# A change to a kernel

A Trainium2 kernel in Tile for eight cores. Each change is traced through the code before it is run; then its result is given, and at the end why.

## The inputs

From the reference program:

~~~python
kernel_name = 'mk_perceiver_d1_seqx_r4_73dd31'
~~~

The reference program's inputs, by name, type and shape, before any split over the cores:

~~~text
x: bfloat16 [1, 128, 512]
ctx_2048: bfloat16 [1, 12544, 512]
mask_BxS2_ff1: bfloat16 [1, 12544]
L0_xattn_Wq: bfloat16 [512, 512]
L0_xattn_bq: bfloat16 [512]
L0_xattn_Wk: bfloat16 [512, 512]
L0_xattn_bk: bfloat16 [512]
L0_xattn_Wv: bfloat16 [512, 512]
L0_xattn_bv: bfloat16 [512]
L0_xattn_Wqf: bfloat16 [64, 32]
L0_xattn_Wkf: bfloat16 [64, 32]
L0_xattn_Wo: bfloat16 [512, 512]
L0_xattn_bo: bfloat16 [512]
L0_attn_w_qkv: bfloat16 [1536, 512]
L0_attn_w_swiglu: bfloat16 [4096, 512]
L0_attn_w_out: bfloat16 [512, 2048]
L0_ffn_w_router: bfloat16 [2, 512]
L0_ffn_w_fc: bfloat16 [2, 2048, 512]
L0_ffn_w_proj: bfloat16 [2, 512, 2048]
~~~

## The kernel

This version passes the check below.

~~~python
from contextlib import ExitStack
import concourse.bass as bass
from concourse import mybir
from concourse.masks import make_identity, make_upper_triangular
AF = mybir.ActivationFunctionType
OP = mybir.AluOpType
BF = mybir.dt.bfloat16
F32 = mybir.dt.float32
GROUPS = [list(range(8))]
CORES = ("core_a", "core_b", "hbm")
NTOK = 1568
UNITS = (160, 256, 256, 256, 256, 256, 128)
REM = 32
EPS_LN = 1e-5
EPS_RMS = 1.1920929e-07
def input_shard_spec():
    return {
        "x": (None, CORES, None),
        "ctx_2048": (None, CORES, None),
        "mask_BxS2_ff1": (None, CORES),
        "L0_xattn_Wq": (CORES, None),
        "L0_xattn_bq": (CORES,),
        "L0_xattn_bv": (CORES,),
        "L0_attn_w_out": (None, CORES),
        "L0_ffn_w_fc": (None, CORES, None),
        "L0_ffn_w_proj": (None, None, CORES),
    }
def kernel(tc, ins, outs):
    nc = tc.nc
    x_in = ins["x"][0]
    ctx = ins["ctx_2048"][0]
    mask = ins["mask_BxS2_ff1"]
    with (
        tc.sbuf_pool(name="sb", bufs=1) as sb,
        tc.psum_pool(name="ps", bufs=1) as ps,
        nc.allow_non_contiguous_dma(reason="small vectors"),
        nc.allow_low_precision(reason="zeros and ones"),
        ExitStack() as stack,
    ):
        def bank(tag, shape, dt=F32):
            return ps.tile(shape, dt, tag=tag, name=tag)
        idb = sb.tile([128, 128], BF, name="idb")
        make_identity(nc, idb[:])
        rows = sb.tile([32, 128], BF, name="rows")
        nc.gpsimd.memset(rows[:], 0.0)
        def load_blocks(dst, src, engines=None):
            for i in range(4):
                eng = nc.sync if engines is None else engines[i % len(engines)]
                eng.dma_start(
                    out=dst[32 * i:32 * i + 32],
                    in_=src[:, 128 * i:128 * i + 128].rearrange("(j b) e -> b j e", b=32),
                )
        def blocks_T(dst, X):
            nc.vector.transpose(
                dst.rearrange("p c (j b) -> p j c b", b=32),
                X.rearrange("p j (a c) -> p j c a", c=4),
            )
        def col4(ap, c):
            return ap.rearrange("p (j c) -> p c j", c=4)[:, c]
        starts = [sum(UNITS[:u]) for u in range(len(UNITS))]
        xg = [sb.tile([128, n // 32, 128], BF, name=f"xg{u}") for u, n in enumerate(UNITS)]
        ct = [sb.tile([128, 4, n], BF, name=f"ct{u}") for u, n in enumerate(UNITS)]
        def load_ctx(u, engines=None):
            load_blocks(xg[u], ctx[starts[u]:starts[u] + UNITS[u]], engines)
        nfull = (NTOK - REM) // 128
        nc.scalar.dma_start(out=rows[0:4, :], in_=ins["L0_xattn_bk"][:].rearrange("(m p) -> m p", p=128))
        nc.scalar.dma_start(out=rows[5:5 + nfull, :], in_=mask[0, REM:NTOK].rearrange("(t p) -> t p", p=128))
        nc.scalar.dma_start(
            out=rows[4:5, :].rearrange("o (r a) -> o r a", r=4),
            in_=mask[0:1, 0:REM].rearrange("o (r a) -> o r a", r=1).to_broadcast([1, 4, REM]),
        )
        wk_n = sb.tile([128, 4, 512], BF, name="wk_n")
        wv_n = sb.tile([128, 4, 512], BF, name="wv_n")
        def load_nat(eng, dst, src, m0, m1):
            eng.dma_start(out=dst[:, m0:m1], in_=src[128 * m0:128 * m1].rearrange("(m p) e -> p m e", p=128))
        load_nat(nc.sync, wk_n, ins["L0_xattn_Wk"], 0, 1)
        load_nat(nc.sync, wk_n, ins["L0_xattn_Wk"], 1, 2)
        load_nat(nc.sync, wk_n, ins["L0_xattn_Wk"], 2, 4)
        load_ctx(0, (nc.scalar, nc.sync))
        load_nat(nc.sync, wv_n, ins["L0_xattn_Wv"], 0, 2)
        load_nat(nc.sync, wv_n, ins["L0_xattn_Wv"], 2, 4)
        load_ctx(1)
        wkf_n = sb.tile([64, 4, 32], BF, name="wkf_n")
        wqf_n = sb.tile([64, 2, 32], BF, name="wqf_n")
        nc.gpsimd.dma_start(out=wkf_n[:, 0], in_=ins["L0_xattn_Wkf"][:, :])
        nc.gpsimd.dma_start(out=wqf_n[:, 0], in_=ins["L0_xattn_Wqf"][:, :])
        x_own = sb.tile([16, 512], BF, name="x_own")
        nc.gpsimd.dma_start(out=x_own[:], in_=x_in[:, :])
        va = sb.tile([128, 1 + nfull, 16, 33], BF, name="va")
        nc.gpsimd.memset(va[:, 0, :, 32], 0.0)
        ones = sb.tile([128, 128], BF, name="ones")
        nc.gpsimd.memset(ones[:], 1.0 / 512.0)
        def const_col(val, name):
            t = sb.tile([128, 1], F32, name=name)
            nc.gpsimd.memset(t[:], val)
            return t
        eps_ln = const_col(EPS_LN, "eps_ln")
        eps_lr = const_col(EPS_RMS * EPS_LN, "eps_lr")
        eps_rm = const_col(EPS_RMS, "eps_rm")
        eps_y = const_col(1e-6, "eps_y")
        kvs = sb.tile([128, 8, 66], BF, name="kvs")
        nc.gpsimd.memset(kvs[:], 0.0)
        bq_c = sb.tile([64, 1], BF, name="bq_c")
        nc.gpsimd.dma_start(out=bq_c[:], in_=ins["L0_xattn_bq"][:].rearrange("(p o) -> p o", o=1))
        bv_b = sb.tile([128, 64], BF, name="bv_b")
        nc.gpsimd.dma_start(
            out=bv_b[:], in_=ins["L0_xattn_bv"][:].rearrange("(o f) -> o f", o=1).to_broadcast([128, 64])
        )
        bo_c = sb.tile([128, 4], BF, name="bo_c")
        nc.gpsimd.dma_start(out=bo_c[:], in_=ins["L0_xattn_bo"][:].rearrange("(p c) -> p c", c=4))
        rt_n = sb.tile([2, 512], BF, name="rt_n")
        nc.gpsimd.dma_start(out=rt_n[:], in_=ins["L0_ffn_w_router"][:, :])
        wq_x = sb.tile([128, 2, 128], BF, name="wq_x")
        load_ctx(2)
        load_blocks(wq_x, ins["L0_xattn_Wq"])
        load_ctx(3)
        wo_x = sb.tile([128, 16, 128], BF, name="wo_x")
        load_blocks(wo_x, ins["L0_xattn_Wo"])
        load_ctx(4)
        load_ctx(5)
        load_ctx(6)
        pid = nc.sync.partition_id()
        qkv_x = sb.tile([128, 6, 128], BF, name="qkv_x")
        for t in range(3):
            load_blocks(qkv_x[:, 2 * t:2 * t + 2], ins["L0_attn_w_qkv"][bass.ds(pid * 64 + 512 * t, 64)])
        sw_x = sb.tile([128, 16, 128], BF, name="sw_x")
        for t in range(2):
            load_blocks(sw_x[:, 8 * t:8 * t + 8], ins["L0_attn_w_swiglu"][bass.ds(pid * 256 + 2048 * t, 256)])
        wout_n = sb.tile([128, 4, 256], BF, name="wout_n")
        nc.sync.dma_start(out=wout_n[:], in_=ins["L0_attn_w_out"][:, :].rearrange("(m p) h -> p m h", p=128))
        fc_x = sb.tile([128, 16, 128], BF, name="fc_x")
        for e in range(2):
            load_blocks(fc_x[:, 8 * e:8 * e + 8], ins["L0_ffn_w_fc"][e])
        pj_n = sb.tile([128, 2, 4, 256], BF, name="pj_n")
        for e in range(2):
            nc.sync.dma_start(
                out=pj_n[:, e], in_=ins["L0_ffn_w_proj"][e].rearrange("(m p) h -> p m h", p=128)
            )
        def exchange(dst, src, **pattern):
            with tc.collective(replica_groups=GROUPS, shared_outs=[dst], sems=1) as cc:
                (recv,) = cc.sems
                inc = cc.remote_dma_broadcast_einops(dst, src, remote_sem=recv, **pattern)
                cc.wait_inc(recv, inc, acquire=[dst])
        def bc4(ap):
            return ap.rearrange("p (o t) -> p o t", o=1).to_broadcast([128, 4, 16])
        stack.enter_context(tc.manual_schedule(engines={
            mybir.EngineType.PE, mybir.EngineType.Activation, mybir.EngineType.DVE}))
        nc.scalar.preload_act_table_set("natural_log_exp_and_others")
        wkT = sb.tile([128, 4, 512], BF, name="wkT")
        wvT = sb.tile([128, 4, 512], BF, name="wvT")
        wkfT = sb.tile([128, 64], BF, name="wkfT")
        wqfT = sb.tile([64, 64], BF, name="wqfT")
        cols = sb.tile([128, 32], F32, name="cols")
        def proj_T(dst, nat, m, tag, copy):
            t = bank(tag, [128, 4, 128], BF)
            for c in range(4):
                nc.tensor.transpose(t[:, c], col4(nat[:, m], c), idb[:])
            copy(dst[:, :, 128 * m:128 * m + 128], t[:])
        proj_T(wkT, wk_n, 0, "kp0", nc.vector.tensor_copy)
        proj_T(wkT, wk_n, 1, "kp1", nc.scalar.copy)
        proj_T(wkT, wk_n, 2, "kp2", nc.vector.tensor_copy)
        proj_T(wkT, wk_n, 3, "kp3", nc.scalar.copy)
        t = bank("tp", [128, 4, 128], BF)
        nc.tensor.transpose(t[:, 2, 0:32], rows[:], idb[0:32, 0:32])
        blocks_T(ct[0], xg[0])
        nc.vector.tensor_copy(cols[:], t[:, 2, 0:32])
        nc.gpsimd.tensor_copy(va[0:REM, 0, :, 32], cols[0:REM, 4:5].to_broadcast([REM, 16]))
        for k in range(1, 1 + nfull):
            nc.gpsimd.tensor_copy(va[:, k, :, 32], cols[:, 4 + k:5 + k].to_broadcast([128, 16]))
        for m in range(3):
            nc.gpsimd.tensor_copy(wkf_n[:, 1 + m], wkf_n[:, 0])
        nc.gpsimd.tensor_copy(wqf_n[:, 1], wqf_n[:, 0])
        idf = sb.tile([128, 128], F32, name="idf")
        make_identity(nc, idf[:])
        tri = sb.tile([128, 128], BF, name="tri")
        make_upper_triangular(nc, tri[:], 1.0, True)
        kt = [sb.tile([128, 4, 256], BF, name=f"kt{s}") for s in range(2)]
        kp = [sb.tile([128, 2, 16, 64], BF, name=f"kp{s}") for s in range(2)]
        state = {"first": True}
        kv_bank = {}
        def emit_K(u, half):
            n, ktT = UNITS[u], kt[u % 2]
            p = bank("kt", [128, 2, 256])
            for mm in range(2):
                m = 2 * half + mm
                for c in range(4):
                    nc.tensor.matmul(p[:, mm, :n], wkT[:, c, 128 * m:128 * m + 128], ct[u][:, c, :n],
                                     start=(c == 0), stop=(c == 3))
            for mm in range(2):
                m = 2 * half + mm
                if u == 0:
                    nc.scalar.activation(ktT[:, m, 128:256], p[:, mm, REM:n], AF.Identity, bias=cols[:, m:m + 1])
                    nc.scalar.activation(
                        ktT[:, m, 0:128].rearrange("p (r a) -> p r a", r=4),
                        p[:, mm, 0:REM].rearrange("p (r a) -> p r a", r=1).to_broadcast([128, 4, REM]),
                        AF.Identity, bias=cols[:, m:m + 1])
                else:
                    nc.scalar.activation(ktT[:, m, :n], p[:, mm, :n], AF.Identity, bias=cols[:, m:m + 1])
        def tile_of(u, i):
            return 2 * u + i
        def emit_V(u, i):
            k = tile_of(u, i)
            p = bank("v", [128, 512])
            for c in range(4):
                if k == 0:
                    nc.tensor.matmul(p[32 * c:32 * c + 32], ct[u][:, c, 0:REM], wvT[:, c], start=True, stop=True)
                else:
                    t0 = REM + 128 * (k - 1) - starts[u]
                    nc.tensor.matmul(p[:], ct[u][:, c, t0:t0 + 128], wvT[:, c], start=(c == 0), stop=(c == 3))
            nc.vector.tensor_scalar(va[:, k, :, 0:32], p[:].rearrange("p (h d) -> p h d", d=32),
                                    cols[:, 4 + k:5 + k], None, OP.mult)
        def emit_kp(u, split):
            nt = (UNITS[u] + 127) // 128
            ktT, kpT = kt[u % 2], kp[u % 2]
            pb = [bank(f"kp{i}", [128, 2, 4, 64]) for i in range(4)]
            for t in range(nt):
                for m in range(4):
                    for i in range(4):
                        nc.tensor.matmul(pb[i][:, t, m], ktT[32 * i:32 * i + 32, m, 128 * t:128 * t + 128],
                                         wkfT[32 * i:32 * i + 32, :], start=True, stop=True)
            for i in range(4):
                o = kpT[:].rearrange("p t (m i) f -> p t m i f", i=4)[:, 0:nt, :, i]
                if split and i % 2:
                    nc.vector.tensor_scalar(o, pb[i][:, 0:nt], 0.0, None, OP.max)
                else:
                    nc.scalar.activation(o, pb[i][:, 0:nt], AF.Relu)
        def emit_kv(u):
            nt, kpT = (UNITS[u] + 127) // 128, kp[u % 2]
            for t in range(nt):
                k = tile_of(u, t)
                for h in range(16):
                    r, odd = h // 2, h % 2
                    nc.tensor.matmul(kv_bank[0][64 * odd:64 * odd + 64, r], kpT[:, t, h], va[:, k, h],
                                     start=state["first"] and r == 0, stop=u == len(UNITS) - 1,
                                     skip_group_check=True)
                state["first"] = False
        xT = sb.tile([128, 4, 16], F32, name="xT")
        xb = sb.tile([128, 4, 16], F32, name="xb")
        def norm_a(xT, name):
            x16 = sb.tile([128, 4, 16], BF, name=name + "_x16")
            nc.vector.tensor_copy(x16[:], xT)
            return x16
        def norm_b(xT, x16, name):
            st = bank("tp", [128, 16])
            for c in range(4):
                nc.tensor.matmul(st[:], ones[:], x16[:, c], start=(c == 0), stop=(c == 3))
            xc = sb.tile([128, 4, 16], F32, name=name + "_xc")
            nc.vector.tensor_tensor(xc[:], xT, bc4(st[:]), OP.subtract)
            xq = sb.tile([128, 4, 16], BF, name=name + "_xq")
            nc.scalar.activation(xq[:], xc[:], AF.Square)
            return xc, xq
        def norm_c(xc, xq, name, scale, eps, residual=None):
            vr = bank("tp", [128, 16])
            for c in range(4):
                nc.tensor.matmul(vr[:], ones[:], xq[:, c], start=(c == 0), stop=(c == 3))
            rs = sb.tile([128, 16], F32, name=name + "_rs")
            nc.scalar.activation(rs[:], vr[:], AF.Ln, scale=scale, bias=eps[:])
            nc.scalar.activation(rs[:], rs[:], AF.Exp, scale=-0.5)
            xn = sb.tile([128, 4, 16], BF, name=name + "_xn")
            nc.vector.tensor_tensor(xn[:], xc[:], bc4(rs[:]), OP.mult)
            if residual is None:
                return xn
            v2 = sb.tile([128, 16], F32, name=name + "_v2")
            nc.scalar.activation(v2[:], vr[:], AF.Ln, bias=eps_ln[:])
            nc.scalar.activation(v2[:], v2[:], AF.Exp, scale=-0.5)
            xr = sb.tile([128, 4, 16], F32, name=name + "_xr")
            nc.gpsimd.tensor_tensor(xr[:], xc[:], bc4(v2[:]), OP.mult)
            nc.gpsimd.tensor_tensor(xr[:], xr[:], residual, OP.add)
            return xn, xr
        wqT = sb.tile([128, 4, 64], BF, name="wqT")
        woT = sb.tile([128, 4, 512], BF, name="woT")
        qkvT = sb.tile([128, 4, 192], BF, name="qkvT")
        swT = sb.tile([128, 4, 512], BF, name="swT")
        fcT = sb.tile([128, 4, 512], BF, name="fcT")
        xn0a = sb.tile([128, 4, 128], BF, name="xn0a")
        bqf = sb.tile([64, 1], F32, name="bqf")
        bvf = sb.tile([128, 2, 32], F32, name="bvf")
        qT = sb.tile([64, 128], BF, name="qT")
        qpT = sb.tile([128, 128], BF, name="qpT")
        sel = sb.tile([128, 16], BF, name="sel")
        q = {}
        def task_x():
            t = bank("tp", [128, 5, 64], BF)
            for c in range(4):
                nc.tensor.transpose(t[:, c, 0:16], col4(x_own[:], c), idb[0:16, 0:16])
            nc.tensor.transpose(t[0:64, 4], wqf_n[:].rearrange("p r d -> p (r d)"), idb[0:64, 0:64])
            nc.vector.tensor_copy(xT[:], t[:, 0:4, 0:16])
            nc.vector.tensor_copy(wqfT[:], t[0:64, 4])
            nc.vector.tensor_copy(bqf[:], bq_c[:])
            nc.vector.tensor_copy(bvf[:].rearrange("p a b -> p (a b)"), bv_b[:])
            nc.vector.tensor_tensor(xb[:], xT[:], bo_c[:].rearrange("p (c o) -> p c o", o=1).to_broadcast([128, 4, 16]), OP.add)
            q["x16"] = norm_a(xT[:], "n0")
            nc.vector.tensor_reduce(sel[:], idb[:].rearrange("p (r t) -> p t r", t=16), mybir.AxisListType.X, OP.add)
        def task_n1():
            q["xc"] = norm_b(xT[:], q["x16"], "n0")
        def task_n2():
            xn0 = norm_c(*q["xc"], "n0", 1.0, eps_ln)
            exchange(xn0a[:], xn0[:], repeat="R p c t -> S p c (R t)")
        def task_q():
            pq = bank("tp", [64, 128])
            for c in range(4):
                nc.tensor.matmul(pq[:], wqT[:, c], xn0a[:, c], start=(c == 0), stop=(c == 3))
            nc.scalar.activation(qT[:], pq[:], AF.Identity, bias=bqf[:])
        def task_qf():
            pqf = bank("tp", [128, 128])
            for h in range(2):
                nc.tensor.matmul(pqf[64 * h:64 * h + 64], wqfT[32 * h:32 * h + 32], qT[32 * h:32 * h + 32], start=True, stop=True)
            nc.scalar.activation(qpT[:], pqf[:], AF.Relu)
        side = {
            1: [task_x],
            2: [task_n1, lambda: blocks_T(wqT, wq_x)],
            3: [task_n2, lambda: blocks_T(woT[:, :, 0:256], wo_x[:, 0:8])],
            4: [lambda: blocks_T(woT[:, :, 256:512], wo_x[:, 8:16]), lambda: blocks_T(qkvT, qkv_x),
                lambda: nc.gpsimd.tensor_scalar(qkvT[:, :, 0:64], qkvT[:, :, 0:64], -1.0, None, OP.mult)],
            5: [task_q, lambda: blocks_T(swT[:, :, 0:256], sw_x[:, 0:8])],
            6: [task_qf, lambda: blocks_T(swT[:, :, 256:512], sw_x[:, 8:16])],
        }
        last = len(UNITS) - 1
        for u, n in enumerate(UNITS):
            if u == 0:
                proj_T(wvT, wv_n, 0, "kv", nc.vector.tensor_copy)
                proj_T(wvT, wv_n, 1, "kp0", nc.vector.tensor_copy)
                emit_K(u, 0)
                proj_T(wvT, wv_n, 2, "kp1", nc.vector.tensor_copy)
                proj_T(wvT, wv_n, 3, "kp2", nc.vector.tensor_copy)
                t = bank("kp3", [128, 64], BF)
                nc.tensor.transpose(t[:], wkf_n[:].rearrange("p r d -> p (r d)"), idb[0:64, 0:64])
                nc.vector.tensor_copy(wkfT[:], t[:])
                kv_bank[0] = bank("kv", [128, 8, 33])
                emit_K(u, 1)
                emit_V(u, 0)
                blocks_T(ct[1], xg[1])
                emit_V(u, 1)
                emit_kp(u, False)
                continue
            emit_K(u, 0)
            emit_V(u, 0)
            if u < last:
                blocks_T(ct[u + 1], xg[u + 1])
            emit_K(u, 1)
            emit_kv(u - 1)
            emit_kp(u, u == last)
            if n == 256:
                emit_V(u, 1)
            for task in side.get(u, ()):
                task()
        emit_kv(last)
        kvp = kv_bank[0]
        nc.vector.tensor_copy(kvs[0:64, :, 0:33], kvp[0:64])
        nc.scalar.copy(kvs[64:128, :, 33:66], kvp[64:128])
        kvr = sb.tile([128, 8, 66], BF, name="kvr")
        exchange(kvr[:], kvs[:], rearrange="R p S f -> S p R f")
        woutT = sb.tile([128, 2, 512], BF, name="woutT")
        pjT = sb.tile([128, 2, 2, 512], BF, name="pjT")
        rtT = sb.tile([128, 4, 2], BF, name="rtT")
        def fill_T(dst, blk, tag, copy):
            t = bank(tag, [128, 4, 128], BF)
            for m in range(4):
                nc.tensor.transpose(t[:, m], blk(m), idb[:])
            copy(dst.rearrange("p (m o) -> p m o", m=4), t[:])
        fill_T(woutT[:, 0], lambda m: wout_n[:, m, 0:128], "kp0", lambda o, i: nc.vector.tensor_scalar(o, i, 0.5, None, OP.mult))
        fill_T(woutT[:, 1], lambda m: wout_n[:, m, 128:256], "kp1", lambda o, i: nc.scalar.mul(o, i, 0.5))
        t = bank("kp2", [128, 4, 2], BF)
        for c in range(4):
            nc.tensor.transpose(t[:, c], col4(rt_n[:], c), idb[0:2, 0:2])
        nc.vector.tensor_copy(rtT[:, :, 1:2], t[:, :, 1:2])
        nc.vector.tensor_scalar(rtT[:, :, 0:1], t[:, :, 0:1], -1.0, None, OP.mult)
        po = bank("kt", [128, 2, 33])
        for r in range(8):
            nc.tensor.matmul(po[:], qpT[:], kvr[:, r], start=(r == 0), stop=(r == 7))
        rin = sb.tile([128, 2, 1], F32, name="rin")
        o1 = sb.tile([128, 2, 32], F32, name="o1")
        o2 = sb.tile([128, 2, 32], BF, name="o2")
        nc.vector.tensor_scalar(rin[:], po[:, :, 32:33], 1e-8, None, OP.add)
        for h in range(2):
            nc.vector.scalar_tensor_tensor(o1[:, h], bvf[:, h], po[:, h, 32:33], po[:, h, 0:32], OP.mult, OP.add)
        nc.vector.reciprocal(rin[:], rin[:])
        nc.vector.tensor_tensor(o2[:], o1[:], rin[:].to_broadcast([128, 2, 32]), OP.mult)
        pt = bank("v", [64, 128], BF)
        nc.tensor.transpose(pt[:], o2[:].rearrange("p a b -> p (a b)"), idb[:])
        oT = sb.tile([64, 128], BF, name="oT")
        nc.vector.tensor_copy(oT[:], pt[:])
        oTr = sb.tile([128, 4, 16], BF, name="oTr")
        exchange(oTr[:], oT[:], rearrange="R (p c) (S t) -> S (R p) c t", sizes={"c": 4, "p": 16, "t": 16})
        for hc in range(2):
            fill_T(pjT[:, 0, hc], lambda m: pj_n[:, 0, m, 128 * hc:128 * hc + 128], f"kp{hc}",
                   nc.vector.tensor_copy if hc else nc.scalar.copy)
        blocks_T(fcT[:, :, 0:128], fc_x[:, 0:4])
        py = bank("kt", [128, 4, 16])
        for m in range(4):
            for k in range(4):
                nc.tensor.matmul(py[:, m], col4(woT[:, k], m), oTr[:, k], start=(k == 0), stop=(k == 3))
        x16 = sb.tile([128, 4, 16], BF, name="x16")
        nc.vector.tensor_tensor(x16[:], py[:], xb[:], OP.add)
        x1 = sb.tile([128, 4, 16], F32, name="x1")
        nc.vector.tensor_tensor(x1[:], py[:], xb[:], OP.add)
        xc, xq = norm_b(x1[:], x16, "n1")
        xn1, xr1 = norm_c(xc, xq, "n1", 1.0 + EPS_RMS, eps_lr, x1[:])
        xn1a = sb.tile([128, 4, 128], BF, name="xn1a")
        exchange(xn1a[:], xn1[:], repeat="R p c t -> S p c (R t)")
        for hc in range(2):
            fill_T(pjT[:, 1, hc], lambda m: pj_n[:, 1, m, 128 * hc:128 * hc + 128], f"kp{hc}",
                   nc.vector.tensor_copy if hc else nc.scalar.copy)
        pqkv = bank("v", [128, 3, 64])
        for c in range(4):
            nc.tensor.matmul(pqkv[:].rearrange("p s d -> p (s d)"), xn1a[:, c], qkvT[:, c], start=(c == 0), stop=(c == 3))
        ss = sb.tile([128, 2], F32, name="ss")
        junk = sb.tile([128, 2, 64], F32, name="junk")
        for s in range(2):
            nc.scalar.activation(junk[:, s], pqkv[:, s], AF.Square, accum_out=ss[:, s:s + 1])
        ssa = sb.tile([128, 8, 2], F32, name="ssa")
        exchange(ssa[:], ss[:], repeat="R p f -> S p R f")
        blocks_T(fcT[:, :, 128:256], fc_x[:, 4:8])
        rq = sb.tile([128, 2], F32, name="rq")
        nc.vector.tensor_reduce(rq[:], ssa[:].rearrange("p r s -> p s r"), mybir.AxisListType.X, OP.add)
        nc.scalar.activation(rq[:], rq[:], AF.Ln, scale=1.0 / 512.0, bias=eps_rm[:])
        nc.scalar.activation(rq[:], rq[:], AF.Exp, scale=-0.5)
        wb = sb.tile([128, 2, 64], BF, name="wb")
        nc.scalar.activation(wb[:, 1], pqkv[:, 1], AF.Exp, scale=rq[:, 1:2])
        nc.vector.tensor_tensor(wb[:, 0], pqkv[:, 2], wb[:, 1], OP.mult)
        eq = sb.tile([128, 64], F32, name="eq")
        nc.scalar.activation(eq[:], pqkv[:, 0], AF.Exp, scale=rq[:, 0:1])
        nc.scalar.activation(eq[:], eq[:], AF.Ln, bias=1.0)
        pc = bank("kt", [64, 2, 128])
        for s in (1, 0):
            nc.tensor.matmul(pc[:, s], wb[:, s], tri[:], start=True, stop=True)
        pe_ = bank("tp", [64, 128])
        nc.tensor.transpose(pe_[:], eq[:], idf[:])
        dn = sb.tile([64, 128], F32, name="dn")
        nc.scalar.activation(dn[:], pc[:, 1], AF.Ln, bias=eps_y[0:64])
        nc.vector.tensor_tensor(dn[:], pe_[:], dn[:], OP.add)
        nc.scalar.activation(dn[:], dn[:], AF.Exp, scale=-1.0)
        yT = sb.tile([64, 128], BF, name="yT")
        nc.vector.tensor_tensor(yT[:], pc[:, 0], dn[:], OP.mult)
        yTa = sb.tile([128, 4, 128], BF, name="yTa")
        exchange(yTa[:], yT[:], repeat="R (p c) t -> S (R p) c t", sizes={"c": 4, "p": 16})
        nc.scalar.preload_act_table(AF.Tanh)
        blocks_T(fcT[:, :, 256:384], fc_x[:, 8:12])
        pg = bank("kp0", [128, 2, 128])
        pu = bank("kp1", [128, 2, 128])
        for s, pp in ((1, pg), (0, pu)):
            for hc in range(2):
                for k in range(4):
                    nc.tensor.matmul(pp[:, hc], swT[:, k, 256 * s + 128 * hc:256 * s + 128 * hc + 128], yTa[:, k],
                                     start=(k == 0), stop=(k == 3))
        ge = sb.tile([128, 2, 128], F32, name="ge")
        nc.scalar.activation(ge[:], pg[:], AF.Tanh, scale=0.5)
        nc.scalar.preload_act_table_set("natural_log_exp_and_others")
        gs = sb.tile([128, 2, 128], F32, name="gs")
        nc.vector.scalar_tensor_tensor(gs[:], ge[:], 1.0, pg[:], OP.add, OP.mult)
        hT = sb.tile([128, 2, 128], BF, name="hT")
        nc.vector.tensor_tensor(hT[:], pu[:], gs[:], OP.mult)
        pz = bank("kp2", [128, 4, 128])
        for m in range(4):
            for hc in range(2):
                nc.tensor.matmul(pz[:, m], col4(woutT[:, hc], m), hT[:, hc], start=(hc == 0), stop=(hc == 1))
        zs = sb.tile([128, 8, 4, 16], BF, name="zs")
        zv = zs[:].rearrange("p s m t -> p m s t")
        nc.vector.tensor_copy(zv[:, 0:2], pz[:, 0:2].rearrange("p m (s t) -> p m s t", t=16))
        nc.scalar.copy(zv[:, 2:4], pz[:, 2:4].rearrange("p m (s t) -> p m s t", t=16))
        zr = sb.tile([128, 8, 64], BF, name="zr")
        exchange(zr[:], zs[:].rearrange("p s m t -> p s (m t)"), rearrange="R p S f -> S p R f")
        blocks_T(fcT[:, :, 384:512], fc_x[:, 12:16])
        pzs = bank("kt", [128, 4, 16])
        for r in range(8):
            nc.tensor.matmul(pzs[:].rearrange("p c t -> p (c t)"), idb[:], zr[:, r], start=(r == 0), stop=(r == 7))
        x26 = sb.tile([128, 4, 16], BF, name="x26")
        nc.vector.tensor_tensor(x26[:], pzs[:], xr1[:], OP.add)
        x2 = sb.tile([128, 4, 16], F32, name="x2")
        nc.vector.tensor_tensor(x2[:], pzs[:], xr1[:], OP.add)
        xc, xq = norm_b(x2[:], x26, "n2")
        xn2 = norm_c(xc, xq, "n2", 1.0, eps_ln)
        xn2a = sb.tile([128, 4, 128], BF, name="xn2a")
        exchange(xn2a[:], xn2[:], repeat="R p c t -> S p c (R t)")
        pout = bank("v", [16, 512])
        for c in range(4):
            nc.tensor.matmul(col4(pout[:], c), x2[:, c], idf[:], start=(c == 0), stop=False, skip_group_check=True)
        pf = [bank("kp0", [128, 2, 128]), bank("kp1", [128, 2, 128])]
        prt = bank("tp", [128, 1])
        aT = sb.tile([128, 2, 2, 128], BF, name="aT")
        lT = sb.tile([128, 2, 2, 128], BF, name="lT")
        lw = sb.tile([128, 2, 2, 128], BF, name="lw")
        for e in range(2):
            for hc in range(2):
                for k in range(4):
                    nc.tensor.matmul(pf[e][:, hc], fcT[:, k, 256 * e + 128 * hc:256 * e + 128 * hc + 128], xn2a[:, k],
                                     start=(k == 0), stop=(k == 3))
            if e == 0:
                for c in range(4):
                    for s in range(2):
                        nc.tensor.matmul(prt[:], xn2a[:, c], rtT[:, c, s:s + 1], start=(c + s == 0), stop=(c + s == 4))
            nc.scalar.activation(lT[:, e], pf[e][:], AF.Square)
            nc.vector.tensor_scalar(lw[:, e], pf[e][:], 0.0, 0.25, OP.is_ge, OP.max)
            nc.vector.tensor_tensor(aT[:, e], lT[:, e], lw[:, e], OP.mult)
        dl = sb.tile([128, 1], F32, name="dl")
        ad = sb.tile([128, 1], F32, name="ad")
        gt = sb.tile([128, 2], F32, name="gt")
        nc.vector.tensor_copy(dl[:], prt[:])
        nc.scalar.activation(ad[:], dl[:], AF.Abs)
        nc.scalar.activation(ad[:], ad[:], AF.Exp, scale=-1.0)
        nc.vector.tensor_scalar(ad[:], ad[:], 1.0, None, OP.add)
        nc.vector.reciprocal(ad[:], ad[:])
        nc.vector.tensor_scalar(gt[:, 0:1], dl[:], 0.0, ad[:], OP.is_le, OP.mult)
        nc.vector.tensor_scalar(gt[:, 1:2], dl[:], 0.0, ad[:], OP.is_gt, OP.mult)
        pp = [bank("kp2", [128, 512]), bank("kp3", [128, 512])]
        for e in range(2):
            for hc in range(2):
                nc.tensor.matmul(pp[e][:], aT[:, e, hc], pjT[:, e, hc], start=(hc == 0), stop=(hc == 1))
        f0 = sb.tile([128, 512], F32, name="f0")
        nc.scalar.activation(f0[:], pp[0][:], AF.Copy, scale=gt[:, 0:1])
        fs = sb.tile([128, 512], BF, name="fs")
        nc.vector.scalar_tensor_tensor(fs[:], pp[1][:], gt[:, 1:2], f0[:], OP.mult, OP.add)
        fr = sb.tile([128, 512], BF, name="fr")
        exchange(fr[:], fs[:], rearrange="R (S t) f -> S (R t) f")
        nc.tensor.matmul(pout[:], sel[:], fr[:], start=False, stop=True, skip_group_check=True)
        ob = sb.tile([16, 512], BF, name="ob")
        nc.vector.tensor_copy(ob[:, 0:256], pout[:, 0:256])
        nc.scalar.copy(ob[:, 256:512], pout[:, 256:512])
        oa = sb.tile([128, 512], BF, name="oa")
        exchange(oa[:], ob[:], repeat="R t f -> S (R t) f")
        nc.sync.dma_start(out=outs[0][0], in_=oa[:])
~~~

## The check

Each version is built for the chip and then run in the instruction-level simulator with its race detector on. The run must end, and the outputs must be finite and agree with the reference within bounds. A version can fail by a data race, a semaphore race, a deadlock, NaN or inf, wrong values, a read of memory that it has not written, or a refusal by the build. The simulator fills memory that was never written with NaN and refuses most reads of bytes that still belong to an earlier tile. Tile gives a tile its slot at its first write; tiles of one tag take their slots in the order in which the code first writes them, while other ready work may be reordered; a deadlock over slots is found when the kernel is built.

## Change 1, to the kernel above

~~~diff
--- before.py
+++ after.py
@@ -43,29 +43,30 @@
         make_identity(nc, idb[:])
         rows = sb.tile([32, 128], BF, name="rows")
         nc.gpsimd.memset(rows[:], 0.0)
-        def load_blocks(dst, src, engines=None):
-            for i in range(4):
-                eng = nc.sync if engines is None else engines[i % len(engines)]
-                eng.dma_start(
-                    out=dst[32 * i:32 * i + 32],
-                    in_=src[:, 128 * i:128 * i + 128].rearrange("(j b) e -> b j e", b=32),
-                )
-        def blocks_T(dst, X):
+        def load_blocks(dst, src):
+            J = dst.shape[1]
+            nc.sync.dma_start(
+                out=dst.rearrange("(i b) j e -> i b j e", b=32),
+                in_=src.rearrange("(b j) (i e) -> i b j e", j=J, e=128),
+            )
+        def blocks_T(dst, X, j0=0, j1=None):
+            J = X.shape[1]
+            j1 = J if j1 is None else j1
             nc.vector.transpose(
-                dst.rearrange("p c (j b) -> p j c b", b=32),
-                X.rearrange("p j (a c) -> p j c a", c=4),
+                dst.rearrange("p c (b j) -> p j c b", j=J)[:, j0:j1],
+                X.rearrange("p j (a c) -> p j c a", c=4)[:, j0:j1],
             )
         def col4(ap, c):
             return ap.rearrange("p (j c) -> p c j", c=4)[:, c]
         starts = [sum(UNITS[:u]) for u in range(len(UNITS))]
         xg = [sb.tile([128, n // 32, 128], BF, name=f"xg{u}") for u, n in enumerate(UNITS)]
         ct = [sb.tile([128, 4, n], BF, name=f"ct{u}") for u, n in enumerate(UNITS)]
-        def load_ctx(u, engines=None):
-            load_blocks(xg[u], ctx[starts[u]:starts[u] + UNITS[u]], engines)
+        def load_ctx(u):
+            load_blocks(xg[u][:], ctx[starts[u]:starts[u] + UNITS[u]])
         nfull = (NTOK - REM) // 128
-        nc.scalar.dma_start(out=rows[0:4, :], in_=ins["L0_xattn_bk"][:].rearrange("(m p) -> m p", p=128))
-        nc.scalar.dma_start(out=rows[5:5 + nfull, :], in_=mask[0, REM:NTOK].rearrange("(t p) -> t p", p=128))
-        nc.scalar.dma_start(
+        nc.gpsimd.dma_start(out=rows[0:4, :], in_=ins["L0_xattn_bk"][:].rearrange("(m p) -> m p", p=128))
+        nc.gpsimd.dma_start(out=rows[5:5 + nfull, :], in_=mask[0, REM:NTOK].rearrange("(t p) -> t p", p=128))
+        nc.gpsimd.dma_start(
             out=rows[4:5, :].rearrange("o (r a) -> o r a", r=4),
             in_=mask[0:1, 0:REM].rearrange("o (r a) -> o r a", r=1).to_broadcast([1, 4, REM]),
         )
@@ -73,10 +74,9 @@
         wv_n = sb.tile([128, 4, 512], BF, name="wv_n")
         def load_nat(eng, dst, src, m0, m1):
             eng.dma_start(out=dst[:, m0:m1], in_=src[128 * m0:128 * m1].rearrange("(m p) e -> p m e", p=128))
-        load_nat(nc.sync, wk_n, ins["L0_xattn_Wk"], 0, 1)
-        load_nat(nc.sync, wk_n, ins["L0_xattn_Wk"], 1, 2)
+        load_nat(nc.sync, wk_n, ins["L0_xattn_Wk"], 0, 2)
+        load_ctx(0)
         load_nat(nc.sync, wk_n, ins["L0_xattn_Wk"], 2, 4)
-        load_ctx(0, (nc.scalar, nc.sync))
         load_nat(nc.sync, wv_n, ins["L0_xattn_Wv"], 0, 2)
         load_nat(nc.sync, wv_n, ins["L0_xattn_Wv"], 2, 4)
         load_ctx(1)
@@ -112,25 +112,25 @@
         nc.gpsimd.dma_start(out=rt_n[:], in_=ins["L0_ffn_w_router"][:, :])
         wq_x = sb.tile([128, 2, 128], BF, name="wq_x")
         load_ctx(2)
-        load_blocks(wq_x, ins["L0_xattn_Wq"])
+        load_blocks(wq_x[:], ins["L0_xattn_Wq"])
         load_ctx(3)
         wo_x = sb.tile([128, 16, 128], BF, name="wo_x")
-        load_blocks(wo_x, ins["L0_xattn_Wo"])
+        load_blocks(wo_x[:], ins["L0_xattn_Wo"])
         load_ctx(4)
         load_ctx(5)
         load_ctx(6)
         pid = nc.sync.partition_id()
-        qkv_x = sb.tile([128, 6, 128], BF, name="qkv_x")
+        qkv_x = [sb.tile([128, 2, 128], BF, name=f"qkv_x{t}") for t in range(3)]
         for t in range(3):
-            load_blocks(qkv_x[:, 2 * t:2 * t + 2], ins["L0_attn_w_qkv"][bass.ds(pid * 64 + 512 * t, 64)])
-        sw_x = sb.tile([128, 16, 128], BF, name="sw_x")
+            load_blocks(qkv_x[t][:], ins["L0_attn_w_qkv"][bass.ds(pid * 64 + 512 * t, 64)])
+        sw_x = [sb.tile([128, 8, 128], BF, name=f"sw_x{t}") for t in range(2)]
         for t in range(2):
-            load_blocks(sw_x[:, 8 * t:8 * t + 8], ins["L0_attn_w_swiglu"][bass.ds(pid * 256 + 2048 * t, 256)])
+            load_blocks(sw_x[t][:], ins["L0_attn_w_swiglu"][bass.ds(pid * 256 + 2048 * t, 256)])
         wout_n = sb.tile([128, 4, 256], BF, name="wout_n")
         nc.sync.dma_start(out=wout_n[:], in_=ins["L0_attn_w_out"][:, :].rearrange("(m p) h -> p m h", p=128))
-        fc_x = sb.tile([128, 16, 128], BF, name="fc_x")
+        fc_x = [sb.tile([128, 8, 128], BF, name=f"fc_x{e}") for e in range(2)]
         for e in range(2):
-            load_blocks(fc_x[:, 8 * e:8 * e + 8], ins["L0_ffn_w_fc"][e])
+            load_blocks(fc_x[e][:], ins["L0_ffn_w_fc"][e])
         pj_n = sb.tile([128, 2, 4, 256], BF, name="pj_n")
         for e in range(2):
             nc.sync.dma_start(
@@ -162,7 +162,7 @@
         proj_T(wkT, wk_n, 3, "kp3", nc.scalar.copy)
         t = bank("tp", [128, 4, 128], BF)
         nc.tensor.transpose(t[:, 2, 0:32], rows[:], idb[0:32, 0:32])
-        blocks_T(ct[0], xg[0])
+        blocks_T(ct[0][:], xg[0][:])
         nc.vector.tensor_copy(cols[:], t[:, 2, 0:32])
         nc.gpsimd.tensor_copy(va[0:REM, 0, :, 32], cols[0:REM, 4:5].to_broadcast([REM, 16]))
         for k in range(1, 1 + nfull):
@@ -308,12 +308,12 @@
             nc.scalar.activation(qpT[:], pqf[:], AF.Relu)
         side = {
             1: [task_x],
-            2: [task_n1, lambda: blocks_T(wqT, wq_x)],
-            3: [task_n2, lambda: blocks_T(woT[:, :, 0:256], wo_x[:, 0:8])],
-            4: [lambda: blocks_T(woT[:, :, 256:512], wo_x[:, 8:16]), lambda: blocks_T(qkvT, qkv_x),
+            2: [task_n1, lambda: blocks_T(wqT[:], wq_x[:])],
+            3: [task_n2, lambda: blocks_T(woT[:], wo_x[:], 0, 8)],
+            4: [lambda: blocks_T(woT[:], wo_x[:], 8, 16), lambda: [blocks_T(qkvT[:, :, 64 * t:64 * t + 64], qkv_x[t][:]) for t in range(3)],
                 lambda: nc.gpsimd.tensor_scalar(qkvT[:, :, 0:64], qkvT[:, :, 0:64], -1.0, None, OP.mult)],
-            5: [task_q, lambda: blocks_T(swT[:, :, 0:256], sw_x[:, 0:8])],
-            6: [task_qf, lambda: blocks_T(swT[:, :, 256:512], sw_x[:, 8:16])],
+            5: [task_q, lambda: blocks_T(swT[:, :, 0:256], sw_x[0][:])],
+            6: [task_qf, lambda: blocks_T(swT[:, :, 256:512], sw_x[1][:])],
         }
         last = len(UNITS) - 1
         for u, n in enumerate(UNITS):
@@ -329,14 +329,14 @@
                 kv_bank[0] = bank("kv", [128, 8, 33])
                 emit_K(u, 1)
                 emit_V(u, 0)
-                blocks_T(ct[1], xg[1])
+                blocks_T(ct[1][:], xg[1][:])
                 emit_V(u, 1)
                 emit_kp(u, False)
                 continue
             emit_K(u, 0)
             emit_V(u, 0)
             if u < last:
-                blocks_T(ct[u + 1], xg[u + 1])
+                blocks_T(ct[u + 1][:], xg[u + 1][:])
             emit_K(u, 1)
             emit_kv(u - 1)
             emit_kp(u, u == last)
@@ -385,7 +385,7 @@
         for hc in range(2):
             fill_T(pjT[:, 0, hc], lambda m: pj_n[:, 0, m, 128 * hc:128 * hc + 128], f"kp{hc}",
                    nc.vector.tensor_copy if hc else nc.scalar.copy)
-        blocks_T(fcT[:, :, 0:128], fc_x[:, 0:4])
+        blocks_T(fcT[:, :, 0:256], fc_x[0][:], 0, 4)
         py = bank("kt", [128, 4, 16])
         for m in range(4):
             for k in range(4):
@@ -410,7 +410,7 @@
             nc.scalar.activation(junk[:, s], pqkv[:, s], AF.Square, accum_out=ss[:, s:s + 1])
         ssa = sb.tile([128, 8, 2], F32, name="ssa")
         exchange(ssa[:], ss[:], repeat="R p f -> S p R f")
-        blocks_T(fcT[:, :, 128:256], fc_x[:, 4:8])
+        blocks_T(fcT[:, :, 0:256], fc_x[0][:], 4, 8)
         rq = sb.tile([128, 2], F32, name="rq")
         nc.vector.tensor_reduce(rq[:], ssa[:].rearrange("p r s -> p s r"), mybir.AxisListType.X, OP.add)
         nc.scalar.activation(rq[:], rq[:], AF.Ln, scale=1.0 / 512.0, bias=eps_rm[:])
@@ -435,7 +435,7 @@
         yTa = sb.tile([128, 4, 128], BF, name="yTa")
         exchange(yTa[:], yT[:], repeat="R (p c) t -> S (R p) c t", sizes={"c": 4, "p": 16})
         nc.scalar.preload_act_table(AF.Tanh)
-        blocks_T(fcT[:, :, 256:384], fc_x[:, 8:12])
+        blocks_T(fcT[:, :, 256:512], fc_x[1][:], 0, 4)
         pg = bank("kp0", [128, 2, 128])
         pu = bank("kp1", [128, 2, 128])
         for s, pp in ((1, pg), (0, pu)):
@@ -460,7 +460,7 @@
         nc.scalar.copy(zv[:, 2:4], pz[:, 2:4].rearrange("p m (s t) -> p m s t", t=16))
         zr = sb.tile([128, 8, 64], BF, name="zr")
         exchange(zr[:], zs[:].rearrange("p s m t -> p s (m t)"), rearrange="R p S f -> S p R f")
-        blocks_T(fcT[:, :, 384:512], fc_x[:, 12:16])
+        blocks_T(fcT[:, :, 256:512], fc_x[1][:], 4, 8)
         pzs = bank("kt", [128, 4, 16])
         for r in range(8):
             nc.tensor.matmul(pzs[:].rearrange("p c t -> p (c t)"), idb[:], zr[:, r], start=(r == 0), stop=(r == 7))
~~~

### Trace

1. The diff, hunk by hunk.
 - `load_blocks`: four DMAs become one on `nc.sync`. The source row is now `(b j)` instead of `(j b)`.
 - `blocks_T`: the destination column is `(b j)`, with a range `j0:j1`.
 - `load_ctx`: loses `engines`. The three `rows` DMAs move from `nc.scalar` to `nc.gpsimd`.
 - `wk_n`: loaded as 0:2, then `xg[0]`, then 2:4.
 - `qkv_x`, `sw_x`, `fc_x`: lists of 3, 2 and 2 tiles, with names `qkv_x0..2`, `sw_x0..1`, `fc_x0..1`.
 - `ct`, `wqT`, `woT`, `qkvT`, `swT`, `fcT`: their `blocks_T` calls change arguments. No PSUM tag or explicit semaphore changes.

2. Row permutation for unit 0, n = 160, `J = dst.shape[1]` = 5. The source `"(b j) (i e) -> i b j e"` puts row 5b+j, feature 128i+e at partition 32i+b, slot j. In `blocks_T`, e = 4a+c, and each 32x32 block (b against a) goes to partition 32i+a, column 5b+j of plane c. So partition p, plane c holds feature 4p+c, and the column is the source row. Row 0 gives b=0, j=0, column 0; row 83 gives b=16, j=3, column 83; row 159 gives b=31, j=4, column 159. This is the natural order that `emit_V` slices with `t0` and that the mask columns follow. The two permutations cancel.

3. The other row counts. Units of 256 have J=8; unit 6 of 128 has J=4; Wq has 512/8 = 64 rows, J=2; Wo has 512, J=16; each qkv slice 64, J=2; each swiglu slice 256, J=8; each `fc` expert 2048/8 = 256, J=8. Every one is 32·J, so `rearrange` divides evenly.

4. Do the split transposes cover the whole weights? `blocks_T(woT[:], wo_x[:], 0, 8)` writes columns 16b+j for j 0..7, and the second call j 8..15: all 512. `fcT[:, :, 0:256]` gets j 0..3 after the `oTr` exchange and j 4..7 after `ssa`; `fcT[:, :, 256:512]` gets its halves after `yTa` and after `zr`. All four calls precede the `pf` matmuls. Each half now writes interleaved columns instead of one block, but nothing reads `fcT` between them. `swT` and `qkvT` slices are complete before `pg`, `pu` and `pqkv`.

5. Is the transpose operand legal? The destination has partition, j, c and b, hence three free dimensions, as many as in the old form; the step of b becomes J elements. J=16 gives 32 bytes between elements. The output is SBUF bf16 and each address is a multiple of 2, so the element alignment in the Trainium skill's SBUF page holds. The narrow-write hazard there concerns PSUM, and this output is not PSUM. The step costs speed only.

6. Is the single DMA's SBUF side sound? The view is `dst.rearrange("(i b) j e -> i b j e", b=32)`. As written for J=5, row = 640 elements: [20480,4], [640,32], [128,5], [1,128]. The second dimension steps one partition. The Trainium skill's DMA page warns that an SBUF-side pattern whose non-leading dimension steps whole partitions mis-addresses. Taken literally, only partitions 0, 32, 64 and 96 would be written, and reads of `xg[0]` elsewhere would meet unwritten bytes.

7. Testing that suspicion further. The page's example is `(k p) f -> p k f`, a reordering of partitions. Here i stays outside b, and 32·640 = 20480 is exactly i's step, so i and b together are the plain partition dimension [640,128]. Then j and e join to [1,640], which is the whole tile in order. The split exists so that the shape matches the source. On the source side b steps J·512 and j steps 512, so these join into [512,160], leaving [128,4], [512,160], [1,128]. Each destination is now a whole tile, the case in which these dimensions join; the old `qkv_x[:, 2 * t:2 * t + 2]` slices would not have joined across partitions. The printed lines do not show how `dma_start` lowers this view. The element order is right; the lowering remains the open risk.

8. Descriptor limits: each run is 128 bf16, 256 bytes. The largest load, Wo, has 4·512 = 2048 runs. Even if the slowest dimension were 4 and confined the copy to 4 engines, that is 512 each plus the completion, far below 65,535.

9. The `rows` DMAs on the Pool queue. `nc.gpsimd.memset(rows[:], 0.0)` precedes them and overlaps their bytes; Tile orders these writes by tracked dependencies. They write rows 0..3, rows 5..16 (nfull = 12) and row 4, disjointly. No dtype changes, and plain SWDGE copies are allowed. The transpose of `rows` waits for all three.

10. Order and waits. `load_nat` of 0:2 covers what 0:1 and 1:2 covered, so `proj_T` for m=0 and m=1 waits on one DMA; m=2 and 3 wait on 2:4. Sync issues loads in sequence and none depends on compute, so moving `load_ctx(0)` creates no cycle. The ACT queue loses DMAs and keeps its compute order.

11. New names and space. `qkv_x[t]`, `sw_x[t]` and `fc_x[e]` are each written by their own load before the transpose reads them. The bytes per partition are unchanged: 3·512, 2·2048 and 2·2048. The comprehension lambda over t in `side` runs its three transposes at once with its own t; the `nc.gpsimd.tensor_scalar` on `qkvT[:, :, 0:64]` follows and depends on t=0. All `blocks_T` arguments are now APs through `[:]`, so `.shape` and `rearrange` apply.

12. Weighing. Permutations, coverage, dependencies and space all close. The riskiest access is the destination view in `load_blocks`; `"(i b) j e -> i b j e"` closes it as an in-order split of the partition dimension over a whole tile. If that split were lowered literally, unwritten `xg[0]` bytes in the first `blocks_T` would be met first. The forecast is a pass, with that reservation.

Verdict before the run: it passes the check (chance of passing: 64 in 100).

### Result

The version read memory that it had not written, or went out of bounds.

~~~text
concourse.bass_interp.WorkerFailure: Worker process crashed during simulation: 1 (exit code 1), 2 (exit code 1), 3 (exit code 1), 4 (exit code 1), 5 (exit code 1), 6 (exit code 1), 7 (exit code 1), 8 (exit code 1)
Worker 1 raised ValueError: xg0_107: access pattern [[20480, 4], [128, 160], [1, 128]] at element offset 0, with 2-byte elements, spans bytes [0, 40960) of each partition, counted from the tensor's first byte there, but the tensor's bytes there are [0, 1280). On trn2 a run past the end does not wrap into the next partition: it lands on whatever is allocated after the tensor in the same one. Keep the access inside the tensor, or allocate one tensor that covers the whole range
(The other workers' errors are in this exception's `raised`, and on stderr.)
~~~

## Why change 1 failed

Another version passed the same check. Against the failing version:

~~~diff
--- before.py
+++ after.py
@@ -44,16 +44,15 @@
         rows = sb.tile([32, 128], BF, name="rows")
         nc.gpsimd.memset(rows[:], 0.0)
         def load_blocks(dst, src):
-            J = dst.shape[1]
-            nc.sync.dma_start(
-                out=dst.rearrange("(i b) j e -> i b j e", b=32),
-                in_=src.rearrange("(b j) (i e) -> i b j e", j=J, e=128),
-            )
+            for i in range(4):
+                nc.sync.dma_start(
+                    out=dst[32 * i:32 * i + 32],
+                    in_=src[:, 128 * i:128 * i + 128].rearrange("(j b) e -> b j e", b=32),
+                )
         def blocks_T(dst, X, j0=0, j1=None):
-            J = X.shape[1]
-            j1 = J if j1 is None else j1
+            j1 = X.shape[1] if j1 is None else j1
             nc.vector.transpose(
-                dst.rearrange("p c (b j) -> p j c b", j=J)[:, j0:j1],
+                dst.rearrange("p c (j b) -> p j c b", b=32)[:, j0:j1],
                 X.rearrange("p j (a c) -> p j c a", c=4)[:, j0:j1],
             )
         def col4(ap, c):
@@ -156,6 +155,13 @@
             for c in range(4):
                 nc.tensor.transpose(t[:, c], col4(nat[:, m], c), idb[:])
             copy(dst[:, :, 128 * m:128 * m + 128], t[:])
+        zero = sb.tile([128, 512], BF, name="zero")
+        nc.vector.memset(zero[:], 0.0)
+        def warm(n, tag="v"):
+            w = bank(tag, [128, 512])
+            for _ in range(n):
+                nc.tensor.matmul(w[:], zero[:, 0:128], zero[:], start=True, stop=True)
+        warm(5)
         proj_T(wkT, wk_n, 0, "kp0", nc.vector.tensor_copy)
         proj_T(wkT, wk_n, 1, "kp1", nc.scalar.copy)
         proj_T(wkT, wk_n, 2, "kp2", nc.vector.tensor_copy)
@@ -200,7 +206,7 @@
             return 2 * u + i
         def emit_V(u, i):
             k = tile_of(u, i)
-            p = bank("v", [128, 512])
+            p = bank("tp" if k == 1 else "v", [128, 512])
             for c in range(4):
                 if k == 0:
                     nc.tensor.matmul(p[32 * c:32 * c + 32], ct[u][:, c, 0:REM], wvT[:, c], start=True, stop=True)
~~~

The fault is the SBUF operand in `load_blocks`: `out=dst.rearrange("(i b) j e -> i b j e", b=32)`. It splits the partition dimension into i and b and leaves b, a count of 32, in a later dimension. For `xg0`, one partition's row is 5·128 = 640 elements, so i steps 32·640 = 20480 with count 4, b steps 640 with count 32, j steps 128 with count 5. Because 640 = 5·128, b and j join into [128, 160]. That gives the printed `[[20480, 4], [128, 160], [1, 128]]`. Only dim 0 chooses partitions; the rest runs along one partition: 160·128·2 = 40960 bytes, against the tensor's 640·2 = 1280. The message states this rule, and the Trainium skill's DMA page has it too: later steps apply inside the partition's row.

In the repair, the loop `for i in range(4)` with `out=dst[32 * i:32 * i + 32]` keeps the partitions in dim 0 of each of four DMAs, so the access stays inside the tile. That is a cure, not a silenced check. The move to `"(j b) e -> b j e"`, with the matching `"p c (j b) -> p j c b"`, changes row order only and is not what removes the fault. The other lines that differ, `zero`, `warm(5)` and the `"tp"` tag in `emit_V`, do not touch this operand.

On a chip the data would be misplaced (not run): the skill page, measured on trn2, says such a DMA builds, runs and lands in unrelated SBUF bytes.

The trace in hindsight. Step 6 had the right suspicion and the right rule, and named the four partitions correctly. Step 7 then closed it wrongly with "Here i stays outside b ... so i and b together are the plain partition dimension [640,128]". It assumed that the lowering would fuse i with b on the destination. The source in the same call, `"(b j) (i e) -> i b j e"`, steps i by 128 elements and b by J·512, so i and b cannot fuse there, and the view was split precisely to match it. Step 7 itself wrote the source as `[128,4], [512,160], [1,128]`; giving the destination the same shape joins b with j and yields exactly the refused pattern. Its distinction from `(k p) f -> p k f` was also unsupported, since the page condemns a non-leading dimension that steps whole partitions in general, exempting only a destination walked through a DGE shape register. Nor does a whole tile make these dimensions join, as step 7 claimed: `xg0` is one, and its pattern was refused.

Step 12 repeated that closure. Steps 6 and 12 also expected the first symptom to be a later read of unwritten `xg[0]` bytes; the simulator refused the DMA's own access pattern, which runs past the tensor's bytes in a partition. Step 8's 512 descriptors per engine is sound as a bound but never tested the address. The permutation in step 2 is consistent in flat indexing, yet describes partitions the DMA never reaches.

To carry over. When several DMAs over partition ranges are merged into one, write out the SBUF operand's step and count pairs, and check that every partition step sits in dim 0 and the rest fits one partition's row.
